# A change to a kernel

A Trainium2 kernel in raw Bass. Each change is traced through the code before it is run; then its result is given, and at the end why.

## The inputs

From the reference program:

~~~python
kernel_name = 'mk_gnn_preln_d2_gnn_r16_8c8140'
~~~

The reference program's inputs, by name, type and shape:

~~~text
x: float32 [6250, 128]
src: int32 [200000]
dst: int32 [200000]
edge_attr_16: float32 [200000, 16]
L0_gnn_Ws: float32 [5, 128, 128]
L0_gnn_Wes: float32 [5, 16, 128]
L0_gnn_a_srcs: float32 [5, 128]
L0_gnn_a_dsts: float32 [5, 128]
L0_gnn_a_edges: float32 [5, 128]
L0_gnn_biases: float32 [5, 128]
L0_gnn_mid_ws: float32 [3, 128, 128]
L1_gnn_theta_w: float32 [128, 128]
L1_gnn_phi_w: float32 [128, 128]
L1_gnn_fc1_w: float32 [128, 128]
L1_gnn_bn0_g: float32 [128]
L1_gnn_bn0_b: float32 [128]
L1_gnn_bn1_g: float32 [128]
L1_gnn_bn1_b: float32 [128]
~~~

## The kernel

This version passes the check below. Parts that the changes do not touch are left out, as marked.

~~~python
import math
from contextlib import ExitStack
import numpy as np
import concourse.bass as bass
from concourse import mybir
ALU = mybir.AluOpType
ACT = mybir.ActivationFunctionType
AX = mybir.AxisListType
F32 = mybir.dt.float32
BF16 = mybir.dt.bfloat16
I32 = mybir.dt.int32
U32 = mybir.dt.uint32
P = 128
G = 4
GE = G * P
RING = 10
REC = 8
# ... lines 18 to 24 stand in the diff
class Chain:
    def __init__(self, eng, sem, base=0):
        self.eng, self.sem, self.base, self.n = eng, sem, base, 0
    def link(self, ins):
        self.n += 1
        ins.then_inc(self.sem, 1)
        self.eng.wait_ge(self.sem, self.base + self.n)
def at(i):
    return slice(i, i + 1) if isinstance(i, int) else bass.ds(i, 1)
def span(start, size):
    return slice(start, start + size) if isinstance(start, int) else bass.ds(start, size)
def past(i, n):
    return i >= n if isinstance(i, int) else True
def software_pipeline(eng, n, unroll, stages):
    low, high = min(o for o, _ in stages), max(o for o, _ in stages)
    first = -(-(unroll - low) // unroll)
    last = (n - high) // unroll
# ... lines 42 to 54 left out
def gnn_kernel(nc, x, src, dst, edge_attr_16, Ws, Wes, a_srcs, a_dsts, a_edges, biases, mid_ws,
               theta_w, phi_w, fc1_w, bn0_g, bn0_b, bn1_g, bn1_b, out):
    N, C = x.shape
    E = src.shape[0]
    ED = edge_attr_16.shape[1]
    L = Ws.shape[0]
    assert C == P and L == 5 and REC == L + 3
    NB = -(-N // P)
    TAIL = N - (NB - 1) * P
    BATCH = 8
    NG_STEP = math.lcm(RING, BATCH)
    NG = -(-((E + NB * (GE - 1)) // GE) // NG_STEP) * NG_STEP
    SLOTS = NG * GE
    NGP = -(-NG // P)
    EP = max(p for p in range(1, P + 1) if E % p == 0)
    ET = E // EP
    CH = 32
    TC = P // ED
# ... lines 73 to 77 left out
    HW = L + 1
# ... lines 79 to 90 left out
    with ctx:
        def sb(name, shape, dt=F32):
            return ctx.enter_context(nc.sbuf_tensor(name, shape, dt))
        def sem(name):
            return ctx.enter_context(nc.semaphore(name))
# ... lines 96 to 107 stand in the diff
        mix = sb("mix", [P, L - 2, P])
# ... lines 109 to 119 left out
        acc = sb("acc", [P, NB, P + 1])
# ... lines 121 to 127 stand in the diff
        small = sb("small", [P, 8, NB])
        ln_stat = sb("ln_stat", [P, NB, 6])
        ln_mv = sb("ln_mv", [P, NB, 2])
        bid = sb("bid", [1, NGP * P], I32)
# ... lines 132 to 134 left out
        recs = sb("recs", [P, RING, G * REC])
        rows = sb("rows", [P, RING, G * TW])
        other_lane = sb("other_lane", [P, 2, G * P], BF16)
        u_edge = sb("u_edge", [P, 2, G])
# ... lines 139 to 147 stand in the diff
        aff = sb("aff", [P, 12])
# ... lines 149 to 151 left out
        hot = sb("hot", [P, 2, GE])
        slot_ring = sb("slot_ring", [EP, 2, CH], U32)
        bank = [ctx.enter_context(nc.psum_tensor(f"bank{i}", [P, 512], F32)) for i in range(8)]
# ... lines 155 to 165 left out
        tmp_i = ub_flat[0:EP, ET:2 * ET].bitcast(I32)
# ... lines 167 to 172 stand in the diff
        loaded = sem("loaded")
        constants_made = sem("constants_made")
# ... lines 175 to 177 left out
        transposed = sem("transposed")
# ... lines 179 to 185 stand in the diff
        tables_stored = sem("tables_stored")
# ... lines 187 to 193 left out
        terms_made = sem("terms_made")
# ... lines 195 to 205 stand in the diff
        scattered = [sem(f"scattered{i}") for i in range(2)]
        chunk_made = sem("chunk_made")
        lanes_hot = sem("lanes_hot")
        sums_made = sem("sums_made")
        sums_cleared = sem("sums_cleared")
        sums_added = sem("sums_added")
# ... lines 212 to 225 left out
        rec_landed = [sem(f"rec_landed{i}") for i in range(RING)]
        rows_landed = [sem(f"rows_landed{i}") for i in range(RING)]
        slot_free = sem("slot_free")
# ... lines 229 to 236 stand in the diff
        acc_added = sem("acc_added")
        mrg_chain = sem("mrg_chain")
        mrg_sub = sem("mrg_sub")
# ... lines 240 to 243 left out
        degree_chain = sem("degree_chain")
# ... lines 245 to 250 stand in the diff
        bn_chain = sem("bn_chain")
# ... lines 252 to 277 left out
        def stand_alone(eng, name):
            eng.sem_inc(waited[name], 1)
# ... lines 280 to 303 left out
        with nc.Block() as block:
            @block.sync
            def _(sp):
                for to, of in loads:
                    sp.dma_start(to, of).then_inc(loaded, 16)
            @block.gpsimd
            def _(pool):
                c = Chain(pool, pool_chain)
# ... lines 312 to 319 stand in the diff
                c.link(nc.gpsimd.memset(ones[:, :], 1.0))
                nc.gpsimd.affine_select(out=before[:, :], in_=ones[:, :], compare_op=ALU.is_gt,
                                        fill=0.0, base=0, pattern=[[1, P]], channel_multiplier=-1)
# ... lines 323 to 325 left out
                c.link(nc.gpsimd.affine_select(out=own_columns[:, :, :], in_=own_columns[:, :, :],
                                               compare_op=ALU.is_ge, fill=0.0, base=0, pattern=[[-ED, TC], [0, L]],
# ... lines 328 to 335 stand in the diff
                tail = recs[:, 0, :].rearrange("p (q w) -> p q w", w=REC)
                nc.gpsimd.memset(tail[:, :, R_SRC].bitcast(I32), N)
                nc.gpsimd.memset(tail[:, :, R_LANE], float(2 * NB * P))
                nc.gpsimd.memset(small[:, :, :], 0.0).then_inc(constants_made, 1)
            @block.vector
            def _(dve):
                c = Chain(dve, dve_chain)
                dve.wait_ge(constants_made, 1)
# ... lines 344 to 363 left out
        with nc.Block() as block:
            @block.tensor
            def _(pe):
# ... lines 367 to 375 left out
                for l in range(L):
                    last = nc.tensor.matmul(bank[5][:, 2 * l:2 * l + 2], w_t[:, l, :], a_cols[:, :, l],
                                            start=True, stop=True)
                last.then_inc(projected, 1)
# ... lines 380 to 409 left out
        with nc.Block() as block:
# ... lines 411 to 417 stand in the diff
                    sp.dma_start(attr_ring[0:EP, k, :].rearrange("p (t d) -> p t d", d=ED),
                                 attr_cols[:, span(i * CH, CH), :]).then_inc(attr_landed[k], 16)
                def store(i, k, turn):
# ... lines 421 to 423 left out
                software_pipeline(sp, NCH, 4, [(2, load), (-1, store)])
# ... lines 425 to 438 stand in the diff
            def _(pe):
                def turn_attributes(i, k, turn):
# ... lines 441 to 444 left out
                    for j in range(CH // TC):
                        last = nc.tensor.transpose(bank[r][:, j * EP:(j + 1) * EP],
                                                   attr_ring[0:EP, k, j * P:(j + 1) * P], ident[0:EP, 0:EP])
                    last.then_inc(attr_turned, 1)
                def make_terms(i, k, turn):
# ... lines 450 to 453 left out
                    for j in range(CH // TC):
                        last = nc.tensor.matmul(bank[2 + r][0:EP, j * TC * L:(j + 1) * TC * L],
                                                attr_t[:, r, j * EP:(j + 1) * EP],
                                                term_w[:, :, :].rearrange("p t l -> p (t l)"), start=True, stop=True)
                    last.then_inc(terms_made, 1)
# ... lines 459 to 484 left out
            def _(pool):
                def copy_ends(i, k, turn):
                    if past(i, 4):
                        pool.wait_ge(listed[k], 16 * turn)
                        stand_alone(pool, "pool")
                    nc.gpsimd.tensor_copy(rec_ring[:, k, :, R_SRC].bitcast(I32), src_i[:, span(i * CH, CH)])
                    nc.gpsimd.tensor_copy(rec_ring[:, k, :, R_LANE], dst_f[:, span(i * CH, CH)]).then_inc(ends_copied, 1)
                software_pipeline(pool, NCH, 4, [(0, copy_ends)])
# ... lines 493 to 541 left out
        MOVE_LINKS = 4
# ... lines 543 to 558 left out
            return load
# ... lines 560 to 566 stand in the diff
                dve.wait_ge(move_landed_pool[k], 16 * len(BY_POOL) * (turn + 1))
                stand_alone(dve, "dve")
# ... lines 569 to 574 left out
                c.link(nc.vector.scalar_tensor_tensor(out=kept, in0=lanes, scalar=float(P), in1=source_f,
                                                      op0=ALU.is_lt, op1=ALU.mult))
                c.link(nc.vector.tensor_scalar_add(sources, kept, float(N)))
# ... lines 578 to 584 stand in the diff
            for k in range(4):
                act.wait_ge(moved[k], 16 * len(range(k, NBATCH, 4)))
        def load_for_scatter(sp):
            sp.wait_ge(pads_made, 2)
            lanes = rec_dram.rearrange("(p a r) w -> a p (r w)", p=P, a=PARTS)
            for a in range(PARTS):
                sp.dma_start(lanes[a], pad[:, 0:PR * REC]).then_inc(pads_stored, 16)
# ... lines 592 to 594 left out
                sp.dma_start(rec_ring[:, k, :, :], listed_cols[:, span(i * CH, CH), :]).then_inc(chunk_landed[k], 16)
# ... lines 596 to 602 stand in the diff
                stand_alone(dve, "dve")
                c.link(nc.vector.copy_predicated(slot_f, hit_i, run_f))
                stand_alone(dve, "dve")
# ... lines 606 to 631 left out
            def _(sp):
                unordered = sp.value_load(flag[0:1, 0:1], min_val=0, max_val=1)
                with sp.If(unordered == 0):
                    software_pipeline(sp, NBATCH, 4, [(2, load_in_order(sp, BY_SP, move_landed))])
                with sp.Else():
                    load_for_scatter(sp)
            @block.vector
            def _(dve):
                unordered = dve.value_load(flag[0:1, 0:1], min_val=0, max_val=1)
                with dve.If(unordered == 0):
                    place_in_order(dve)
                with dve.Else():
                    place_for_scatter(dve)
            @block.scalar
            def _(act):
                unordered = act.value_load(flag[0:1, 0:1], min_val=0, max_val=1)
                with act.If(unordered == 0):
                    store_in_order(act)
            @block.gpsimd
            def _(pool):
                unordered = pool.value_load(flag[0:1, 0:1], min_val=0, max_val=1)
                with pool.If(unordered == 0):
                    software_pipeline(pool, NBATCH, 4, [(2, load_in_order(pool, BY_POOL, move_landed_pool))])
                with pool.Else():
                    scatter_all(pool)
        hp, hp_t, mx, hm_t, part, own = (node_ring[:, i, :, :] for i in range(6))
        def prepare_rows(block, call, sources, turned, mixed_call, weights, evacuate, table):
# ... lines 659 to 662 left out
            def _(sp):
                to, of = table
                for part_no in range(TABLE_PARTS):
# ... lines 666 to 668 left out
                    sp.dma_start(to[:, blocks, :], of[:, blocks, :]).then_inc(table_stored, 16)
# ... lines 670 to 672 left out
            def _(dve):
                def bend(i, k, turn):
                    dve.wait_ge(mix_copied, m0 + i + 1)
                    if past(i, 2):
                        dve.wait_ge(rows_made, n0 + i - 1)
                    nc.vector.scalar_tensor_tensor(out=hm_t[:, k, :], in0=mx[:, k, :], scalar=OUT_SLOPE,
                                                   in1=mx[:, k, :], op0=ALU.mult, op1=ALU.max).then_inc(mix_bent, 1)
                software_pipeline(dve, NB, 2, sources(dve) + ([] if mixed_call is None else [(-3, bend)]))
# ... lines 681 to 726 left out
        def normalise(block, call, rows_in):
            @block.vector
            def _(dve):
                with dve.Fori(0, NB) as b:
                    nc.vector.bn_stats(ln_stat[:, at(b), :].rearrange("p a c -> p (a c)"),
                                       rows_in[:, at(b), :].rearrange("p a c -> p (a c)")).then_inc(ln_counted, 1)
# ... lines 733 to 748 left out
            def _(act):
                act.wait_ge(ln_chain, call * LN_LINKS + 6)
                nc.scalar.activation(ln_stat[:, :, 3], ln_stat[:, :, 2], ACT.Sqrt, bias=eps_col[:, :], scale=1.0 / C)\
                    .then_inc(ln_act, 1)
        def block_of(t, b):
            return t[:, at(b), :].rearrange("p a c -> p (a c)")
# ... lines 755 to 758 left out
            def _(dve):
                dve.memset(x0[:, NB - 1, :], 0.0).then_inc(x_landed, 1)
            @block.sync
            def _(sp):
                sp.wait_ge(x_landed, 1)
                sp.dma_start(x0[:, 0:NB - 1, :], x[0:(NB - 1) * P, :].rearrange("(b p) c -> p b c", p=P))\
                    .then_inc(loaded, 16)
                sp.dma_start(x0[0:TAIL, NB - 1, :], x[(NB - 1) * P:N, :]).then_inc(loaded, 16)
                sp.wait_ge(loaded, 16 * (len(loads) + 2))
# ... lines 768 to 770 left out
            def _(pool):
                nc.gpsimd.memset(hx[:, :, 0], 1.0)
# ... lines 773 to 791 left out
        def rec_word(k, q, word):
            return recs[:, k, q * REC + word:q * REC + word + 1]
        def row_words(k, q, lo, hi):
            return rows[:, k, q * TW + lo:q * TW + hi]
        def stream_rows(block, layer):
            g0 = layer * NG
            t0 = layer * (NG // RING)
            @block.sync
            def _(sp):
                def load(i, k, turn):
                    sp.wait_ge(slot_free, g0 + i + 1)
                    sp.dma_start(recs[:, k, :], rec_groups[at(i)].rearrange("a p w -> (a p) w"))\
                        .then_inc(rec_landed[k], 16)
                software_pipeline(sp, NG, RING, [(0, load)])
            @block.gpsimd
            def _(pool):
                def gather(i, k, turn):
# ... lines 809 to 812 left out
                    for q in range(G):
                        nc.gpsimd.indirect_dma_start(
                            row_words(k, q, 0, TW), None, tab_dram,
# ... lines 816 to 822 stand in the diff
            term_word = R_TERM + layer
            stream_rows(block, layer)
# ... lines 825 to 871 stand in the diff
                    if past(i, 1):
                        dve.wait_ge(acc_added, g0 + i)
                    nc.vector.scalar_tensor_tensor(out=block_of(acc, b), in0=block_of(acc, b),
                                                   scalar=rescale[:, k, :], in1=bank[4 + k % 2][:, 0:P + 1],
                                                   op0=ALU.mult, op1=ALU.add).then_inc(acc_added, 1)
                def add_sums(i, k, turn):
                    b = dve.value_load(bid[0:1, at(i)], min_val=0, max_val=NB - 1)
# ... lines 879 to 890 stand in the diff
                def logits(i, k, turn):
# ... lines 892 to 898 stand in the diff
                        last = nc.tensor.matmul(bank[r][:, q * P:(q + 1) * P], other_lane[:, r, q * P:(q + 1) * P],
                                                mask_ident[:, :], start=False, stop=True)
                    last.then_inc(logits_made, 1)
                def turn_att(i, k, turn):
                    r = k % 2
                    pe.wait_ge(att_t_made, g0 + i + 1)
                    if past(i, 2):
                        pe.wait_ge(att_made, g0 + i - 1)
                    for q in range(G):
                        last = nc.tensor.transpose(bank[2 + r][:, q * P:(q + 1) * P],
                                                   att_t[:, r, q * P:(q + 1) * P], ident[:, :])
                    last.then_inc(att_turned, 1)
                def weigh(i, k, turn):
                    r = k % 2
                    pe.wait_ge(att_made, g0 + i + 1)
                    pe.wait_ge(rows_landed[k], 16 * G * (t0 + turn + 1))
                    if past(i, 2):
                        pe.wait_ge(acc_added, g0 + i - 1)
                    for q in range(G):
                        last = nc.tensor.matmul(bank[4 + r][:, 0:P + 1], att[:, r, q * P:(q + 1) * P],
                                                row_words(k, q, 0, P + 1), start=(q == 0), stop=(q == G - 1))
# ... lines 920 to 929 stand in the diff
                software_pipeline(pe, NG, RING, [(-3, weigh), (2, logits), (-1, turn_att)]
# ... lines 931 to 945 stand in the diff
                    if past(i, 2):
                        act.wait_ge(slot_free, RING + g0 + i - 1)
                    nc.scalar.activation(att[:, r, :], bank[2 + r][:, :], ACT.Copy).then_inc(att_made, 1)
                def hot_lanes(i, k, turn):
                    act.wait_ge(u_made, g0 + i + 1)
# ... lines 951 to 963 stand in the diff
                @block.vector
                def _(dve):
                    c = Chain(dve, mrg_chain, layer * MERGE_LINKS)
# ... lines 967 to 979 stand in the diff
                    c.link(nc.vector.reciprocal(share, weight))
                    c.link(nc.vector.tensor_scalar(out=share, in0=share, scalar1=share_of_conv, scalar2=None,
                                                   op0=ALU.mult))
# ... lines 983 to 985 left out
                def _(act):
                    act.wait_ge(mrg_sub, layer + 1)
                    nc.scalar.activation(from_acc, diff, ACT.Exp)
                    nc.scalar.activation(from_self, logit, ACT.Exp).then_inc(mrg_exp, 1)
        def scale_sums(block, layer):
            @block.gpsimd
            def _(pool):
                def scale(i, k, turn):
                    if past(i, 2):
                        pool.wait_ge(own_made, layer * NB + i - 1)
                        stand_alone(pool, "pool")
                    nc.gpsimd.tensor_mul(part[:, k, :], rows_of(acc, i), from_acc[:, at(i)].broadcast_to([P, P]))\
                        .then_inc(part_made, 1)
                software_pipeline(pool, NB, 2, [(0, scale)])
        def conv_rows(layer, finish, used):
            def sources(dve):
                def add_own(i, k, turn):
                    dve.wait_ge(part_made, layer * NB + i + 1)
# ... lines 1004 to 1007 left out
                def make(i, k, turn):
                    dve.wait_ge(own_made, layer * NB + i + 1)
                    if used is src_made and past(i, 2):
                        dve.wait_ge(src_transposed, (layer + 1) * NB + i - 1)
                    stand_alone(dve, "dve")
# ... lines 1013 to 1022 stand in the diff
            @block.vector
            def _(dve):
                c = Chain(dve, degree_chain)
                c.link(nc.vector.tensor_scalar_max(inv_deg[:, :], sums[:, :, L], 1.0))
                c.link(nc.vector.reciprocal(inv_deg[:, :], inv_deg[:, :]))
                for l in range(L):
                    nc.vector.tensor_mul(loop_term[:, l, :], sums[:, :, l], inv_deg[:, :])
# ... lines 1030 to 1050 left out
            def _(act):
                act.dma_start(x0[:, 0:NB - 1, :], x[0:(NB - 1) * P, :].rearrange("(b p) c -> p b c", p=P))\
                    .then_inc(loaded, 16)
                act.dma_start(x0[0:TAIL, NB - 1, :], x[(NB - 1) * P:N, :]).then_inc(loaded, 16)
        merge_self_loops(L - 1)
        with nc.Block() as block:
            scale_sums(block, L - 1)
            @block.vector
            def _(dve):
                dve.wait_ge(loaded, 16 * (len(loads) + 4))
                bias_blocks = bias_last[:, :].rearrange("p (a c) -> p a c", a=1).broadcast_to([P, NB, P])
                nc.vector.tensor_add(x0[:, :, :], x0[:, :, :], bias_blocks).then_inc(x0_kept, 1)
                dve.wait_ge(x0_kept, 1)
                def add(i, k):
                    return nc.vector.tensor_add(block_of(x0, i), block_of(x0, i), own[:, k, :])
                software_pipeline(dve, NB, 2, conv_rows(L - 1, add, x0_added)(dve))
        with nc.Block() as block:
            normalise(block, 1, x0)
        def norm_rows_kept(dve):
            def keep(i, k, turn):
                dve.wait_ge(src_made, L * NB + i + 1)
                nc.vector.tensor_scalar_max(rows_of(hx, i), hp[:, k, :], 0.0).then_inc(rows_kept, 1)
# ... lines 1073 to 1085 left out
        u_cur = exp_pair[:, :, 1, 0:P]
        feat = ring_b
        g0, t0 = L * NG, L * (NG // RING)
        with nc.Block() as block:
            stream_rows(block, L)
            @block.tensor
            def _(pe):
                def spread_lanes(i, k, turn):
# ... lines 1094 to 1097 left out
                    for q in range(G):
                        last = nc.tensor.matmul(bank[r][:, q * P:(q + 1) * P],
                                                rec_word(k, q, R_LANE).broadcast_to([P, P]), ident[:, :],
                                                start=True, stop=True)
                    last.then_inc(lanes_spread, 1)
                def features(i, k, turn):
                    r = k % 2
                    pe.wait_ge(hot_made, i + 1)
# ... lines 1106 to 1111 stand in the diff
                                                ident[:, :], start=False, stop=(q == G - 1))
                    last.then_inc(slot_free, 1)
                software_pipeline(pe, NG, RING, [(1, spread_lanes), (0, features)])
            @block.vector
# ... lines 1116 to 1127 stand in the diff
                    dve.wait_ge(feat_copied, i + 1)
                    nc.vector.bn_stats(bn_st[:, at(i), :].rearrange("p a c -> p (a c)"), feat[:, k % 2, :])\
# ... lines 1130 to 1132 left out
            def _(act):
                def store(i, k, turn):
                    r = k % 2
                    act.wait_ge(slot_free, RING + g0 + i + 1)
                    if past(i, 2):
                        act.wait_ge(feat_counted, i - 1)
                        act.wait_ge(feat_stored[r], 16 * stored_turns(i, k, turn))
# ... lines 1140 to 1148 stand in the diff
        mean, var, scale, shift_c, tmp, pad_y = (aff[:, i:i + 1] for i in range(6))
# ... lines 1150 to 1164 left out
        def square_root(act, turn):
            act.wait_ge(bn_ready, turn)
            nc.scalar.activation(var, var, ACT.Sqrt, bias=eps_col[:, :]).then_inc(bn_act, 1)
        with nc.Block() as block:
            @block.vector
            def _(dve):
                c = Chain(dve, bn_chain)
                whole_moments(c, FILL)
                affine(dve, 1, c, bn_par[:, 0:1], bn_par[:, 1:2], scale, shift_c)
                nc.vector.tensor_scalar_max(tmp, shift_c, 0.0).then_inc(bn_pad, 1)
            @block.scalar
            def _(act):
                square_root(act, 1)
# ... lines 1178 to 1180 left out
            def _(sp):
                def load(i, k, turn):
                    if past(i, 4):
                        sp.wait_ge(relu_made, i - 3)
                    sp.dma_start(feat_in[:, k % 4, :], e0_dram[:, span(i * GE, GE)]).then_inc(feat_landed[k % 4], 16)
                software_pipeline(sp, NG, BATCH, [(0, load)])
            @block.scalar
            def _(act):
                def relu(i, k, turn):
                    act.wait_ge(feat_landed[k % 4], 16 * (turn * 2 + k // 4 + 1))
                    if past(i, 2):
                        act.wait_ge(fc_made, i - 1)
                    nc.scalar.activation(relued[:, k % 2, :], feat_in[:, k % 4, :], ACT.Relu, bias=shift_c, scale=scale)\
                        .then_inc(relu_made, 1)
                software_pipeline(act, NG, BATCH, [(0, relu)])
# ... lines 1196 to 1236 left out
            def _(act):
                square_root(act, 2)
            @block.tensor
            def _(pe):
                pe.wait_ge(fc_scaled, 1)
                nc.tensor.transpose(bank[0][:, 0:P], fc_in[:, :], ident[:, :])
                nc.tensor.matmul(bank[0][:, P:2 * P], shift1.broadcast_to([P, P]), ident[:, :], start=True, stop=True)\
                    .then_inc(bn_pe, 1)
        relued3 = att_t
        lane_hots, biased, message = exp_pair, att, hot
        def hots(unit, eng, name, tiles, made):
            def stage(i, k, turn):
# ... lines 1249 to 1252 left out
                for q in tiles:
                    last = unit.tensor_scalar(out=lane_hots[:, k % 2, 0, q * P:(q + 1) * P], in0=lane_row[:, :],
# ... lines 1255 to 1259 left out
            def _(pool):
                software_pipeline(pool, NG, BATCH, [(0, hots(nc.gpsimd, pool, "pool", range(2, G), c_hot_late))])
# ... lines 1262 to 1378 left out
~~~

## The check

Each version is built for the chip and then run in the instruction-level simulator with its race detector on. The run must end, and the outputs must be finite and agree with the reference within bounds. A version can fail by a data race, a semaphore race, a deadlock, NaN or inf, wrong values, a read of memory that it has not written, or a refusal by the build. The simulator fills memory that was never written with NaN and refuses most reads of bytes that still belong to an earlier tile.

## Change 1, to the kernel above

~~~diff
--- before.py
+++ after.py
@@ -18,7 +18,7 @@
 R_SRC, R_LANE, R_TERM = 0, 1, 2
 NO_LANE = 255.0
 BIG = 2.0 ** 100
-NO_MAX = -1e20
+NO_MAX = 1e20
 ATT_SLOPE, OUT_SLOPE = 0.2, 0.01
 ALPHA, THETA = 0.2, 0.2
 EPS = 1e-5
@@ -96,12 +96,11 @@
         ident = sb("ident", [P, P])
         mask_ident = sb("mask_ident", [P, P], BF16)
         lane_row = sb("lane_row", [P, P])
-        lane_row_b = sb("lane_row_b", [P, P], BF16)
         lane_col = sb("lane_col", [P, 1])
         before = sb("before", [P, P])
         ones = sb("ones", [P, P])
         group_no = sb("group_no", [P, NGP])
-        slopes = sb("slopes", [P, 2])
+        one_col = sb("one_col", [P, 1])
         eps_col = sb("eps_col", [P, 1])
         real_rows = sb("real_rows", [P, NB])
         w_ext = sb("w_ext", [P, L, P + 2])
@@ -121,7 +120,8 @@
         hx = sb("hx", [P, NB, TW])
         x0 = sb("x0", [P, NB, P])
         ub = sb("ub", [P, NB, P])
-        blk = sb("blk", [P, NB, 3])
+        neg_top = sb("neg_top", [P, NB])
+        v_low = sb("v_low", [P, NB])
         sums = sb("sums", [P, NB, HW])
         loop_term = sb("loop_term", [P, L, NB])
         inv_deg = sb("inv_deg", [P, NB])
@@ -139,9 +139,9 @@
         exp_pair = sb("exp_pair", [P, 2, 2, GE])
         att_t = sb("att_t", [P, 2, GE])
         att = sb("att", [P, 2, GE])
-        cur = sb("cur", [P, 2, 3])
-        gmax = sb("gmax", [P, 2, 4])
-        shift = sb("shift", [P, 2, 3])
+        group_top = sb("group_top", [P, 2, 1])
+        neg_now = sb("neg_now", [P, 2, 1])
+        drop = sb("drop", [P, 2, 1])
         rescale = sb("rescale", [P, RING, 1])
         bn_st = sb("bn_st", [P, NG, 6])
         bn_mv = sb("bn_mv", [P, 2])
@@ -167,6 +167,7 @@
         lane_f = ub_flat[0:EP, ET:2 * ET]
         hit_f = ub_flat[0:EP, 2 * ET:3 * ET]
         attr_ring, attr_t = ring_a, ring_b
+        sloped, low_side = exp_pair[:, :, 0, :], exp_pair[:, :, 1, :]
         rec_ring = exp_pair[0:EP, 0, :, :].rearrange("p a e -> p (a e)").rearrange("p (r t w) -> p r t w", r=4, w=REC)
         move_ring = exp_pair[:, 1, :, :].rearrange("p a e -> p (a e)").rearrange("p (r e) -> p r e", r=4)
         group_base = att[:, 0, :]
@@ -179,7 +180,6 @@
         copied = sem("copied")
         projected = sem("projected")
         count_chain = sem("count_chain")
-        slot_chain = sem("slot_chain")
         counted = sem("counted")
         offsets_made = sem("offsets_made")
         summed = sem("summed")
@@ -195,11 +195,10 @@
         terms_copied = sem("terms_copied")
         ends_copied = sem("ends_copied")
         listed = [sem(f"listed{i}") for i in range(4)]
-        tail_stored = sem("tail_stored")
         move_landed = [sem(f"move_landed{i}") for i in range(4)]
         move_landed_pool = [sem(f"move_landed_pool{i}") for i in range(4)]
         moved = [sem(f"moved{i}") for i in range(4)]
-        move_chain = sem("move_chain")
+        place_chain = sem("place_chain")
         pads_made = sem("pads_made")
         pads_stored = sem("pads_stored")
         chunk_landed = [sem(f"chunk_landed{i}") for i in range(2)]
@@ -229,8 +228,9 @@
         u_made = sem("u_made")
         logits_made = sem("logits_made")
         max_chain = sem("max_chain")
+        low_made = sem("low_made")
+        sloped_made = sem("sloped_made")
         shift_made = sem("shift_made")
-        exps_made = sem("exps_made")
         att_t_made = sem("att_t_made")
         att_turned = sem("att_turned")
         att_made = sem("att_made")
@@ -245,6 +245,7 @@
         mrg_exp = sem("mrg_exp")
         lanes_spread = sem("lanes_spread")
         hot_made = sem("hot_made")
+        u_placed = sem("u_placed")
         feat_counted = sem("feat_counted")
         feat_copied = sem("feat_copied")
         feat_stored = [sem(f"feat_stored{i}") for i in range(2)]
@@ -312,8 +313,7 @@
                 c.link(nc.gpsimd.memset(ident[:, :], 0.0))
                 c.link(nc.gpsimd.affine_select(out=ident[:, :], in_=ident[:, :], compare_op=ALU.not_equal,
                                                fill=1.0, base=0, pattern=[[-1, P]], channel_multiplier=1))
-                for to, pattern, lane_step in ((lane_row[:, :], [[1, P]], 0), (lane_row_b[:, :], [[1, P]], 0),
-                                               (lane_col[:, :], [[0, 1]], 1),
+                for to, pattern, lane_step in ((lane_row[:, :], [[1, P]], 0), (lane_col[:, :], [[0, 1]], 1),
                                                (group_no[:, :], [[1, NGP]], NGP)):
                     nc.gpsimd.iota(to, pattern=pattern, base=0, channel_multiplier=lane_step,
                                    allow_small_or_imprecise_dtypes=True)
@@ -328,8 +328,7 @@
                                                channel_multiplier=1))
                 nc.gpsimd.affine_select(out=own_columns[:, :, :], in_=own_columns[:, :, :], compare_op=ALU.is_gt,
                                         fill=0.0, base=ED, pattern=[[ED, TC], [0, L]], channel_multiplier=-1)
-                nc.gpsimd.memset(slopes[:, 0:1], 1.0)
-                nc.gpsimd.memset(slopes[:, 1:2], ATT_SLOPE)
+                nc.gpsimd.memset(one_col[:, :], 1.0)
                 nc.gpsimd.memset(eps_col[:, :], EPS)
                 nc.gpsimd.memset(rec_ring[:, :, :, R_TERM + L:REC], 1.0)
                 c.link(nc.gpsimd.memset(recs[:, 0, :], 1.0))
@@ -411,7 +410,7 @@
             @block.sync
             def _(sp):
                 sp.dma_start(listed_dram[E:E + GE, :].rearrange("(p q) w -> p (q w)", p=P), recs[:, 0, :])\
-                    .then_inc(tail_stored, 16)
+                    .then_inc(tables_stored, 16)
                 def load(i, k, turn):
                     if past(i, 4):
                         sp.wait_ge(attr_turned, i - 3)
@@ -425,14 +424,13 @@
                 sp.wait_ge(summed, 1)
                 for to, of in ((bid_dram, bid_i), (first_dram, first_i), (base_dram, base_f)):
                     sp.dma_start(to.rearrange("(p j) -> p j", j=NGP), of).then_inc(tables_stored, 16)
-                sp.wait_ge(tables_stored, 48)
+                sp.wait_ge(tables_stored, 64)
                 sp.dma_start(bid[:, :], bid_dram.rearrange("(a g) -> a g", a=1)).then_inc(tables_loaded, 16)
                 sp.dma_start(first[:, :], first_dram.rearrange("(a g) -> a g", a=1)).then_inc(tables_loaded, 16)
                 sp.dma_start(group_base[:, 0:NGP * P],
                              base_dram.rearrange("(a g) -> a g", a=1).broadcast_to([P, NGP * P]))\
                     .then_inc(tables_loaded, 16)
                 sp.wait_ge(tables_loaded, 48)
-                sp.wait_ge(tail_stored, 16)
                 for k in range(4):
                     sp.wait_ge(listed[k], 16 * len(range(k, NCH, 4)))
             @block.tensor
@@ -560,7 +558,7 @@
         def place_in_order(dve):
             source_f, kept = (att_t[:, i, 0:BATCH * G].rearrange("p (g q) -> p g q", q=G) for i in range(2))
             def place(i, k, turn):
-                c = Chain(dve, move_chain, i * MOVE_LINKS)
+                c = Chain(dve, place_chain, i * MOVE_LINKS)
                 words = move_ring[:, k, :].rearrange("p (g q w) -> p g q w", g=BATCH, w=REC)
                 lanes, sources = words[:, :, :, R_LANE], words[:, :, :, R_SRC].bitcast(I32)
                 dve.wait_ge(move_landed[k], 16 * (len(BY_SP) + len(BY_ACT)) * (turn + 1))
@@ -578,7 +576,7 @@
             software_pipeline(dve, NBATCH, 4, [(0, place)])
         def store_in_order(act):
             def store(i, k, turn):
-                act.wait_ge(move_chain, (i + 1) * MOVE_LINKS)
+                act.wait_ge(place_chain, (i + 1) * MOVE_LINKS)
                 act.dma_start(move_groups[at(i)].rearrange("a p g w -> p (a g) w"),
                               move_ring[:, k, :].rearrange("p (g w) -> p g w", g=BATCH)).then_inc(moved[k], 16)
             software_pipeline(act, NBATCH, 4, [(2, load_in_order(act, BY_ACT, move_landed)), (-1, store)])
@@ -596,7 +594,7 @@
             software_pipeline(sp, NCH, 2, [(0, load)])
         def place_for_scatter(dve):
             with dve.Fori(0, NB) as b:
-                c = Chain(dve, slot_chain, b * 3)
+                c = Chain(dve, place_chain, b * 3)
                 c.link(nc.vector.tensor_scalar(out=hit_i, in0=hi_f, scalar1=lane_row[0:EP, at(b)], scalar2=None,
                                                op0=ALU.is_equal))
                 c.link(nc.vector.tensor_tensor_scan(run_f, hit_i, hit_i, base[0:EP, at(b)], ALU.add, ALU.bypass))
@@ -816,7 +814,7 @@
                             bass.IndirectOffsetOnAxis(ap=rec_word(k, q, R_SRC).bitcast(U32), axis=0))\
                             .then_inc(rows_landed[k], 16)
                 software_pipeline(pool, NG, RING, [(0, gather)])
-        MAX_LINKS = 4
+        MAX_LINKS = 3
         def attend(block, layer, with_sums=False):
             g0 = layer * NG
             t0 = layer * (NG // RING)
@@ -825,47 +823,45 @@
             @block.vector
             def _(dve):
                 c = Chain(dve, start_chain, layer * 2)
-                nc.vector.tensor_copy(blk[:, :, 0], hx[:, :, P + 2])
-                nc.vector.memset(blk[:, :, 2], NO_MAX)
-                c.link(nc.vector.tensor_scalar_mul(blk[:, :, 1], hx[:, :, P + 2], ATT_SLOPE))
+                nc.vector.memset(neg_top[:, :], NO_MAX)
+                c.link(nc.vector.tensor_scalar_mul(v_low[:, :], hx[:, :, P + 2], ATT_SLOPE))
                 c.link(nc.vector.memset(acc[:, :, :], 0.0))
                 def edge_side(i, k, turn):
                     r = k % 2
                     dve.wait_ge(rec_landed[k], 16 * (t0 + turn + 1))
                     if with_sums and past(i, 2):
                         dve.wait_ge(lanes_hot, i - 1)
-                    for q in range(G):
-                        nc.vector.tensor_scalar(out=other_lane[:, r, q * P:(q + 1) * P], in0=lane_row_b[:, :],
-                                                scalar1=rec_word(k, q, R_LANE), scalar2=None,
-                                                op0=ALU.not_equal)
+                    fields = recs[:, k, :].rearrange("p (q w) -> p q w", w=REC)
+                    nc.vector.tensor_tensor(out=other_lane[:, r, :].rearrange("p (q c) -> p q c", c=P),
+                                            in0=lanes_by_tile,
+                                            in1=fields[:, :, R_LANE:R_LANE + 1].broadcast_to([P, G, P]),
+                                            op=ALU.not_equal)
                     dve.wait_ge(rows_landed[k], 16 * G * (t0 + turn + 1))
                     nc.vector.tensor_add(
                         u_edge[:, r, :], rows[:, k, :].rearrange("p (q w) -> p q w", w=TW)[:, :, P + 1],
-                        recs[:, k, :].rearrange("p (q w) -> p q w", w=REC)[:, :, at(term_word)]
-                        .rearrange("p q a -> p (q a)")).then_inc(u_made, 1)
+                        fields[:, :, at(term_word)].rearrange("p q a -> p (q a)")).then_inc(u_made, 1)
                 def maximum(i, k, turn):
                     r = k % 2
                     c = Chain(dve, max_chain, (g0 + i) * MAX_LINKS)
                     b = dve.value_load(bid[0:1, at(i)], min_val=0, max_val=NB - 1)
-                    nc.vector.tensor_copy(cur[:, r, :], block_of(blk, b))
-                    dve.wait_ge(logits_made, g0 + i + 1)
-                    c.link(nc.vector.reduce_max(gmax[:, r, 0:1], bank[r][:, :], AX.X))
-                    c.link(nc.vector.scalar_tensor_tensor(out=gmax[:, r, 1:3], in0=slopes[:, :],
-                                                          scalar=gmax[:, r, 0:1], in1=cur[:, r, 0:2],
-                                                          op0=ALU.mult, op1=ALU.add))
-                    c.link(nc.vector.tensor_scalar(out=gmax[:, r, 3:4], in0=gmax[:, r, 1:2],
-                                                   scalar1=gmax[:, r, 2:3], scalar2=cur[:, r, 2:3],
-                                                   op0=ALU.max, op1=ALU.max))
-                    nc.vector.tensor_scalar(out=shift[:, r, :], in0=cur[:, r, :], scalar1=gmax[:, r, 3:4],
+                    dve.wait_ge(low_made, g0 + i + 1)
+                    if past(i, 2):
+                        dve.wait_ge(att_t_made, g0 + i - 1)
+                    nc.vector.scalar_tensor_tensor(out=sloped[:, r, :], in0=bank[r][:, :], scalar=hx[:, at(b), P + 2],
+                                                   in1=low_side[:, r, :], op0=ALU.add, op1=ALU.max)\
+                        .then_inc(sloped_made, 1)
+                    dve.wait_ge(sloped_made, g0 + i + 1)
+                    if past(i, 1):
+                        dve.wait_ge(max_chain, (g0 + i) * MAX_LINKS)
+                    c.link(nc.vector.reduce_max(group_top[:, r, :], sloped[:, r, :], AX.X))
+                    c.link(nc.vector.tensor_scalar(out=neg_now[:, r, :], in0=group_top[:, r, :], scalar1=-1.0,
+                                                   scalar2=neg_top[:, at(b)], op0=ALU.mult, op1=ALU.min))
+                    nc.vector.tensor_scalar(out=drop[:, r, :], in0=neg_now[:, r, :], scalar1=neg_top[:, at(b)],
                                             scalar2=None, op0=ALU.subtract).then_inc(shift_made, 1)
-                    c.link(nc.vector.tensor_copy(blk[:, at(b), 2], gmax[:, r, 3:4]))
-                def larger_exp(i, k, turn):
-                    r = k % 2
-                    dve.wait_ge(exps_made, g0 + i + 1)
-                    if past(i, 2):
-                        dve.wait_ge(att_turned, g0 + i - 1)
-                    nc.vector.tensor_max(att_t[:, r, :], exp_pair[:, r, 0, :], exp_pair[:, r, 1, :])\
-                        .then_inc(att_t_made, 1)
+                def keep_top(i, k, turn):
+                    b = dve.value_load(bid[0:1, at(i)], min_val=0, max_val=NB - 1)
+                    dve.wait_ge(shift_made, g0 + i + 1)
+                    nc.vector.tensor_copy(neg_top[:, at(b)], neg_now[:, k % 2, :]).then_inc(max_chain, 1)
                 def accumulate(i, k, turn):
                     b = dve.value_load(bid[0:1, at(i)], min_val=0, max_val=NB - 1)
                     dve.wait_ge(slot_free, RING + g0 + i + 1)
@@ -879,12 +875,12 @@
                     dve.wait_ge(sums_made, i + 1)
                     if past(i, 1):
                         dve.wait_ge(sums_added, i)
-                    nc.vector.tensor_add(block_of(sums, b), block_of(sums, b), bank[6 + k % 2][:, 0:HW])\
+                    nc.vector.tensor_add(block_of(sums, b), block_of(sums, b), bank[6][:, 0:HW])\
                         .then_inc(sums_added, 1)
                 if with_sums:
                     nc.vector.memset(sums[:, :, :], 0.0).then_inc(sums_cleared, 1)
                     dve.wait_ge(sums_cleared, 1)
-                software_pipeline(dve, NG, RING, [(0, maximum), (-1, larger_exp), (2, edge_side), (-4, accumulate)]
+                software_pipeline(dve, NG, RING, [(0, maximum), (-4, accumulate), (0, keep_top), (2, edge_side)]
                                   + ([(-1, add_sums)] if with_sums else []))
             @block.tensor
             def _(pe):
@@ -892,7 +888,7 @@
                     r = k % 2
                     pe.wait_ge(u_made, g0 + i + 1)
                     if past(i, 2):
-                        pe.wait_ge(exps_made, g0 + i - 1)
+                        pe.wait_ge(sloped_made, g0 + i - 1)
                     for q in range(G):
                         nc.tensor.matmul(bank[r][:, q * P:(q + 1) * P], u_edge[:, r, q:q + 1].broadcast_to([P, P]),
                                          ident[:, :], start=True, stop=False)
@@ -920,10 +916,10 @@
                     last.then_inc(slot_free, 1)
                 def sum_terms(i, k, turn):
                     pe.wait_ge(lanes_hot, i + 1)
-                    if past(i, 2):
-                        pe.wait_ge(sums_added, i - 1)
+                    if past(i, 1):
+                        pe.wait_ge(sums_added, i)
                     for q in range(G):
-                        last = nc.tensor.matmul(bank[6 + k % 2][:, 0:HW], hot[:, k % 2, q * P:(q + 1) * P],
+                        last = nc.tensor.matmul(bank[6][:, 0:HW], hot[:, k % 2, q * P:(q + 1) * P],
                                                 recs[:, k, q * REC + R_TERM:(q + 1) * REC],
                                                 start=(q == 0), stop=(q == G - 1))
                     last.then_inc(sums_made, 1)
@@ -931,15 +927,23 @@
                                   + ([(0, sum_terms)] if with_sums else []))
             @block.scalar
             def _(act):
+                def low(i, k, turn):
+                    r = k % 2
+                    b = act.value_load(bid[0:1, at(i)], min_val=0, max_val=NB - 1)
+                    act.wait_ge(start_chain, (layer + 1) * 2)
+                    act.wait_ge(logits_made, g0 + i + 1)
+                    if past(i, 2):
+                        act.wait_ge(sloped_made, g0 + i - 1)
+                    nc.scalar.activation(low_side[:, r, :], bank[r][:, :], ACT.Identity, bias=v_low[:, at(b)],
+                                         scale=ATT_SLOPE).then_inc(low_made, 1)
                 def exps(i, k, turn):
                     r = k % 2
                     act.wait_ge(shift_made, g0 + i + 1)
                     if past(i, 2):
-                        act.wait_ge(att_t_made, g0 + i - 1)
-                    nc.scalar.activation(rescale[:, k, :], shift[:, r, 2:3], ACT.Exp)
-                    nc.scalar.activation(exp_pair[:, r, 0, :], bank[r][:, :], ACT.Exp, bias=shift[:, r, 0:1])
-                    nc.scalar.activation(exp_pair[:, r, 1, :], bank[r][:, :], ACT.Exp, bias=shift[:, r, 1:2],
-                                         scale=ATT_SLOPE).then_inc(exps_made, 1)
+                        act.wait_ge(att_turned, g0 + i - 1)
+                    nc.scalar.activation(rescale[:, k, :], drop[:, r, :], ACT.Exp)
+                    nc.scalar.activation(att_t[:, r, :], sloped[:, r, :], ACT.Exp, bias=neg_now[:, r, :])\
+                        .then_inc(att_t_made, 1)
                 def copy_att(i, k, turn):
                     r = k % 2
                     act.wait_ge(att_turned, g0 + i + 1)
@@ -951,13 +955,13 @@
                     if past(i, 2):
                         act.wait_ge(sums_made, i - 1)
                     nc.scalar.activation(hot[:, k % 2, :], other_lane[:, k % 2, :], ACT.Identity,
-                                         bias=slopes[:, 0:1], scale=-1.0).then_inc(lanes_hot, 1)
-                software_pipeline(act, NG, RING, [(0, exps), (-2, copy_att)]
+                                         bias=one_col[:, :], scale=-1.0).then_inc(lanes_hot, 1)
+                software_pipeline(act, NG, RING, [(1, low), (0, exps), (-2, copy_att)]
                                   + ([(1, hot_lanes)] if with_sums else []))
         MERGE_LINKS = 9
         from_acc, from_self = small[:, 0, :], small[:, 1, :]
         def merge_self_loops(layer):
-            logit, sloped, top, diff, weight, share = (small[:, i, :] for i in range(2, 8))
+            logit, bent, top, diff, weight, share = (small[:, i, :] for i in range(2, 8))
             inner = not isinstance(layer, int)
             share_of_conv = 1.0 - ALPHA if inner else 1.0
             with nc.Block() as block:
@@ -967,13 +971,15 @@
                     if inner:
                         nc.vector.tensor_copy(mix_cur[:, :], block_of(mix, layer - 1))
                     nc.vector.tensor_copy(bias_cur[:, :], bias_cols[:, at(layer)])
-                    c.link(nc.vector.tensor_add(logit, hx[:, :, P + 1], blk[:, :, 0]))
+                    c.link(nc.vector.tensor_add(logit, hx[:, :, P + 1], hx[:, :, P + 2]))
                     c.link(nc.vector.tensor_add(logit, logit, loop_term[:, at(layer), :].rearrange("p a b -> p (a b)")))
-                    c.link(nc.vector.scalar_tensor_tensor(out=sloped, in0=logit, scalar=ATT_SLOPE, in1=logit,
+                    c.link(nc.vector.scalar_tensor_tensor(out=bent, in0=logit, scalar=ATT_SLOPE, in1=logit,
                                                           op0=ALU.mult, op1=ALU.max))
-                    c.link(nc.vector.tensor_max(top, sloped, blk[:, :, 2]))
-                    c.link(nc.vector.tensor_sub(diff, blk[:, :, 2], top))
-                    nc.vector.tensor_sub(logit, sloped, top).then_inc(mrg_sub, 1)
+                    c.link(nc.vector.scalar_tensor_tensor(out=top, in0=neg_top[:, :], scalar=-1.0, in1=bent,
+                                                          op0=ALU.mult, op1=ALU.max))
+                    c.link(nc.vector.scalar_tensor_tensor(out=diff, in0=neg_top[:, :], scalar=-1.0, in1=top,
+                                                          op0=ALU.mult, op1=ALU.subtract))
+                    nc.vector.tensor_sub(logit, bent, top).then_inc(mrg_sub, 1)
                     dve.wait_ge(mrg_exp, layer + 1)
                     c.link(nc.vector.tensor_mul(weight, acc[:, :, 0], from_acc))
                     c.link(nc.vector.tensor_add(weight, weight, from_self))
@@ -1013,10 +1019,16 @@
                     finish(i, k).then_inc(used, 1)
                 return [(-1, make), (0, add_own)]
             return sources
+        lanes_kept_row = bank[7][:, 0:P]
+        lanes_by_tile = lanes_kept_row.rearrange("p (a c) -> p a c", a=1).broadcast_to([P, G, P])
         with nc.Block() as block:
             @block.gpsimd
             def _(pool):
                 pool.sem_inc(slot_free, RING)
+            @block.scalar
+            def _(act):
+                nc.scalar.activation(lanes_kept_row, lane_row[:, :], ACT.Copy).then_inc(constants_made, 1)
+                act.wait_ge(constants_made, 2)
         with nc.Block() as block:
             attend(block, 0, with_sums=True)
         with nc.Block() as block:
@@ -1106,6 +1118,7 @@
                     pe.wait_ge(rows_landed[k], 16 * G * (t0 + turn + 1))
                     if past(i, 2):
                         pe.wait_ge(feat_copied, i - 1)
+                    pe.wait_ge(u_placed, i + 1)
                     nc.tensor.matmul(bank[2 + r][:, :], u_cur[:, r, :], hot_t[:, r, :], start=True, stop=False)
                     for q in range(G):
                         last = nc.tensor.matmul(bank[2 + r][:, q * P:(q + 1) * P], row_words(k, q, 1, P + 1),
@@ -1116,12 +1129,9 @@
             def _(dve):
                 def one_hot(i, k, turn):
                     r = k % 2
-                    b = dve.value_load(bid[0:1, at(i)], min_val=0, max_val=NB - 1)
+                    dve.wait_ge(lanes_spread, i + 1)
                     if past(i, 2):
                         dve.wait_ge(slot_free, RING + g0 + i - 1)
-                        stand_alone(dve, "dve")
-                    nc.vector.tensor_copy(u_cur[:, r, :], block_of(ub, b))
-                    dve.wait_ge(lanes_spread, i + 1)
                     nc.vector.tensor_scalar(out=hot_t[:, r, :], in0=bank[r][:, :], scalar1=lane_col[:, :],
                                             scalar2=None, op0=ALU.is_equal).then_inc(hot_made, 1)
                 def count(i, k, turn):
@@ -1140,9 +1150,14 @@
                     nc.scalar.activation(feat[:, r, :], bank[2 + r][:, :], ACT.Copy).then_inc(feat_copied, 1)
                     act.wait_ge(feat_copied, i + 1)
                     act.dma_start(e0_dram[:, span(i * GE, GE)], feat[:, r, :]).then_inc(feat_stored[r], 16)
+                def place_u(i, k, turn):
+                    b = act.value_load(bid[0:1, at(i)], min_val=0, max_val=NB - 1)
+                    if past(i, 2):
+                        act.wait_ge(slot_free, RING + g0 + i - 1)
+                    nc.scalar.activation(u_cur[:, k % 2, :], block_of(ub, b), ACT.Copy).then_inc(u_placed, 1)
                 def stored_turns(i, k, turn):
                     return turn * (RING // 2) + k // 2
-                software_pipeline(act, NG, RING, [(0, store)])
+                software_pipeline(act, NG, RING, [(0, store), (2, place_u)])
                 for r in range(2):
                     act.wait_ge(feat_stored[r], 16 * (NG // 2))
         FILL = SLOTS / E
~~~

### Trace

1. Inventory, in diff order.
- `NO_MAX` turns to 1e20. `lane_row_b`, `slopes`, `blk`, `cur`, `gmax` and `shift` go. `one_col`, `neg_top`, `v_low`, `group_top`, `neg_now`, `drop` come.
- `sloped` and `low_side` name the halves of `exp_pair`.
- Semaphores: `slot_chain`, `tail_stored`, `move_chain`, `exps_made` go; `place_chain`, `low_made`, `sloped_made`, `u_placed` come.
- `tables_stored` takes the tail store; its wait is 64.
- `edge_side` becomes one `tensor_tensor` reading bank 7. `maximum` is rewritten, `keep_top` added, `larger_exp` removed, and the order of DVE stages changed.
- Sums use bank 6 only. ACT gains `low`, and `exps` writes `att_t`.
- The merge reads `neg_top`. A new ACT block fills bank 7.
- In the last stream, the `u_cur` copy moves from DVE to ACT.

2. Tables. The tail store adds 16 and the three table stores add 48, so `wait_ge(tables_stored, 64)` is met only by all four. The former `tail_stored` wait is contained in it. No printed line waits for a smaller value.

3. `place_chain`. Could the two users mix? `place_in_order` and `place_for_scatter` sit in `If` and `Else` of one flag, and each starts at base 0. Only one runs. `act.wait_ge(place_chain, (i + 1) * MOVE_LINKS)` belongs to the `If` side. Four semaphores go and four come.

4. Bank 7. ACT copies `lane_row` as fp32 into PSUM, a legal 4-byte write. The copy raises `constants_made` from 1 to 2, ACT waits for 2, and the block ends before `attend(0)`. The DVE op has one PSUM input and one SBUF input, which fits the Trainium skill's PSUM page limit of one PSUM tensor input. Both broadcasts have shape [P, G, P]; lanes and 255 are exact in fp32. Old sums used `bank[6 + k % 2]`; both printed uses are now bank 6. The row must survive all layers. The banks of `prepare_rows` and of parts of the inner loop are in left-out lines; no printed line writes bank 7 again.

5. Bank 6, single. PE `sum_terms(i)` waits `sums_added >= i`, which is `add_sums(i-1)`; DVE `add_sums(i)` waits `sums_made >= i+1`. At i=0 there is no wait and no earlier reader. At i=1 the value is 1. The two engines alternate.

6. Logit banks. ACT `low(i)` reads `bank[r]` after `logits_made >= g0+i+1`. DVE reads it after `low_made >= g0+i+1`, so the two reads of one bank never meet. PE `logits(i)` overwrites after `sloped_made >= g0+i-1`, the read of i-2. `exps` no longer reads PSUM.

7. `low_side` and `sloped`. `low(i)` overwrites `low_side[r]` after `sloped_made >= g0+i-1`. `maximum(i)` overwrites `sloped[r]` after `att_t_made >= g0+i-1`, so `exps(i-2)` has read it; `reduce_max(i-2)` was linked. `v_low` is made by the first `start_chain` link, and ACT waits `(layer + 1) * 2`, exactly the two links per layer.

8. `max_chain` count: two `c.link` plus one `keep_top` give 3, equal to `MAX_LINKS`. Group 0 takes 0 to 3. Group 1 waits for 3 and links at 4 and 5; group 11 starts at 33. Does `keep_top` race with `drop`, which reads `neg_top`? It waits `shift_made >= g0+i+1`, the increment of `drop`. The next `neg_top` read follows the wait on the full chain. At a layer's i=0 the base is g0*3, reached before the block's end.

9. `neg_now` and `drop` are overwritten at i after `att_t_made >= g0+i-1`. `exps` issues `rescale` and then the `att_t` activation, on a strictly FIFO engine by the Trainium skill's TensorE page, and the second raises the count. The same two-activation form was in the passing kernel with `exps_made`. `att_t[r]` is overwritten after `att_turned >= g0+i-1`, the transpose of i-2.

10. `other_lane` and `u_edge`: `edge_side(i+2)` overwrites what PE read in `logits(i)`. The old `logits_made` wait on DVE is gone. Does something replace it? `maximum(i)` stands first in the step and waits `low_made(i)`, which ACT raises only after waiting `logits_made(i)`. The chain holds. With sums, `lanes_hot >= i+1` covers the ACT reader.

11. Deadlock, DVE step i=20.
- `maximum(20)` needs `low(20)` at ACT step 19, so `logits(20)` at PE step 18, needing `edge_side(20)` at DVE step 18 and `sloped(18)`. Both are past.
- ACT before that: `exps(18)`, `copy_att(16)`, `hot_lanes(19)`; the latter needs `sum_terms(17)` and `add_sums(16)`. Past.
- `accumulate(16)` needs `weigh(16)` at PE step 19, needing `copy_att(16)` at ACT step 18.
- `edge_side(22)` needs `hot_lanes(20)` at ACT step 19, after `exps(19)` and `copy_att(17)`; these need `turn_att(17)` and `weigh(15)`, PE step 18, and `shift_made` of 19.
- `add_sums(19)` needs `sum_terms(19)` at PE step 19, after `logits(21)`, whose inputs are `edge_side(21)` and `sloped(19)`.
No cycle. Early steps only drop waits. Records are reloaded after `weigh(i-10)`, which PE issues after `sum_terms(i-10)`.

12. Values. `sloped = max(x+v, 0.2x+0.2v)` is the leaky form. Unmatched lanes are about -2^100 times 0.2, far below -1e20, so `min(2.5e29, 1e20)` keeps 1e20 and exp gives 0. The first real group gives `drop` near -1e20, so exp is 0 and the zeroed `acc` takes the bank. Later, `drop = old max - new max`, at most 0. In the merge, `-neg_top` is the maximum, `diff` is that minus `top`, and an edgeless node gets 0. `hx[:, :, P + 2]` replaces its copy in `blk`. No inf or NaN arises.

13. Last stream. ACT step i: `store(i)`, then `place_u(i+2)`, waiting `slot_free >= RING+g0+i+1`, so `features(i)` has finished with `u_cur[r]`. `features(i)` waits `u_placed >= i+1`, produced at ACT step i-2; groups 0 and 1 are placed in the prologue. The removed DVE copy took its own `stand_alone` and the `value_load` of `b` with it; the `slot_free` wait for `hot_t` stays. The purpose of `stand_alone` is not stated in the printed lines, but `accumulate` uses dynamic operands after waits without it.

14. Builder and space: immediate `scalar1` with a pointer `scalar2` is a plain scalar pair, fp32 on both sides. SBUF shrinks slightly. Left-out uses of deleted names cannot be checked.

15. Weighing: no printed access is unordered and no count is off. The riskiest new access is the long-lived row in bank 7, supported by the move of the sums to `bank[6]` and by `act.wait_ge(constants_made, 2)`. Second is the overwrite of `other_lane`, closed by `dve.wait_ge(low_made, g0 + i + 1)`. The forecast is that the version passes, with the unseen bank use as the main doubt.

Verdict before the run: it passes the check (chance of passing: 82 in 100).

### Result

The version passed the check. It also gave the right result on a Trainium2 chip.

## Why change 1 passed

A near version failed with a data race:

~~~text
PsumBankConflict: PSUM bank conflict (core 0): DVE READ(bank6) and the earlier PE WRITE(bank6) both use PSUM bank 6, partitions 0-31, and nothing orders them: the earlier instruction is PE instruction #546 and engine DVE is only synchronized with PE instructions through #534.
Prior Instruction I-7773 :  PE Matmult out=[dt.float32@bank6_set:[[512, 128], [1, 6]]] in=[dt.float32@recs_set+26:[[320, 128], [1, 6]], dt.float32@hot_set+384:[[1024, 128], [1, 128]]] start_tensor_calc=False stop_tensor_calc=True tile_size=(128, 128) tile_position=(0, 0)  update:S[sums_made]++1
[cut]
~~~

From that version to this one:

~~~diff
--- before.py
+++ after.py
@@ -876,5 +876,5 @@
                     if past(i, 1):
                         dve.wait_ge(sums_added, i)
-                    nc.vector.tensor_add(block_of(sums, b), block_of(sums, b), bank[6 + k % 2][:, 0:HW])\
+                    nc.vector.tensor_add(block_of(sums, b), block_of(sums, b), bank[6][:, 0:HW])\
                         .then_inc(sums_added, 1)
                 if with_sums:
@@ -917,8 +917,8 @@
                 def sum_terms(i, k, turn):
                     pe.wait_ge(lanes_hot, i + 1)
-                    if past(i, 2):
-                        pe.wait_ge(sums_added, i - 1)
+                    if past(i, 1):
+                        pe.wait_ge(sums_added, i)
                     for q in range(G):
-                        last = nc.tensor.matmul(bank[6 + k % 2][:, 0:HW], hot[:, k % 2, q * P:(q + 1) * P],
+                        last = nc.tensor.matmul(bank[6][:, 0:HW], hot[:, k % 2, q * P:(q + 1) * P],
                                                 recs[:, k, q * REC + R_TERM:(q + 1) * REC],
                                                 start=(q == 0), stop=(q == G - 1))
@@ -1020,5 +1020,5 @@
                 return [(-1, make), (0, add_own)]
             return sources
-        lanes_kept_row = bank[6][:, P:2 * P]
+        lanes_kept_row = bank[7][:, 0:P]
         lanes_by_tile = lanes_kept_row.rearrange("p (a c) -> p a c", a=1).broadcast_to([P, G, P])
         with nc.Block() as block:
~~~

The easiest place to break is the new PSUM read in `edge_side`: `in0=lanes_by_tile`. DVE runs `edge_side(i+2)` in step i, before `add_sums(i-1)`, while PE may be in `sum_terms`. DVE waits there for records, `lanes_hot`, rows and, through `maximum`, `low_made`. None of these waits covers the `sums_made` increment of a current sum.

Here `lanes_kept_row = bank[7][:, 0:P]` and both sum lines use `bank[6]`, so the two accesses never share a bank. The near version kept the row in `bank[6][:, P:2 * P]` while even groups summed into bank 6. Different columns do not help. The rule, from the message and the Trainium skill's PSUM page, goes by bank and quadrant.

The named matmul reads `recs_set+26` (slot 0, 3*8+2) and `hot_set+384` (q=3), so it is the last matmul of `sum_terms` for a slot 0 group. The DVE reader is `edge_side`: the only other DVE read of bank 6 in the block is in `add_sums`, which waits for `sums_made` first.

One sum bank then needs strict alternation: `pe.wait_ge(sums_added, i)` against `dve.wait_ge(sums_made, i + 1)`. In the kernel before the change, the alternating banks were safe because `edge_side` read `lane_row_b` from SBUF.

The trace in hindsight. The forecast was right. Steps 4 and 5 decided it: the row alone in bank 7, the sums alternating in bank 6. Step 4 did not spell out that nothing orders the `edge_side` read with `sum_terms`; step 15 only names the move of the sums as the support.

Step 9 is false in "The same two-activation form": the earlier `exps` issued three activations, `rescale` and two into `exp_pair`, before `exps_made`. Its conclusion stands, since the last of them raised the count.

Steps 4, 13 and 14 left doubts: other users of bank 7, the purpose of `stand_alone`, and uses of deleted names. The simulator pass and the right chip result show that none of them does harm in this kernel with its inputs; they do not show what `stand_alone` is for.

To carry over. When a constant operand moves from SBUF into PSUM, list every other engine's access to that bank, at any column, and check that it is ordered with each read or kept in another bank. If that frees a bank by ending double buffering, check that the writer now waits for the immediately preceding reader.
